# A change to a kernel

A Trainium2 kernel in raw Bass. Each change is traced through the code before it is run; then its result is given, and at the end why.

## The inputs

From the reference program:

~~~python
kernel_name = 'mk_seq_postln_d2_jaxref_r4_2f2ebc'
~~~

The reference program's inputs, by name, type and shape:

~~~text
L0_attn_x: float32 [8, 512, 256]
L0_attn_past_kv: float32 [16, 16, 16]
L0_attn_W_qkv: float32 [256, 768]
L0_attn_gn_weight: float32 [16]
L0_attn_gn_bias: float32 [16]
L0_ffn_W_fc: float32 [1024, 256]
L0_ffn_ln_w: float32 [1024]
L0_ffn_ln_b: float32 [1024]
L0_ffn_W_proj: float32 [256, 1024]
L1_attn_Wq: float32 [256, 256]
L1_attn_Wk: float32 [256, 256]
L1_attn_Wv: float32 [256, 256]
L1_attn_lambda_params: float32 [4]
L1_attn_g1: float32 [256]
L1_attn_g2: float32 [16]
L1_attn_g3: float32 [256]
L1_attn_W1: float32 [256, 256]
L1_attn_W2: float32 [256, 256]
L1_ffn_w_router: float32 [256, 8]
L1_ffn_wi: float32 [8, 256, 1024]
L1_ffn_wo: float32 [8, 1024, 256]
~~~

## The kernel

This version passes the check below. Parts that the changes do not touch are left out, as marked.

~~~python
from contextlib import ExitStack
import numpy as np
import concourse.bass as bass
from concourse import mybir
F32 = mybir.dt.float32
F32R = mybir.dt.float32r
BF16 = mybir.dt.bfloat16
I32 = mybir.dt.int32
U32 = mybir.dt.uint32
ALU = mybir.AluOpType
ACT = mybir.ActivationFunctionType
AX = mybir.AxisListType
P = 128
BATCH, SEQ, DIM = 8, 512, 256
# ... lines 15 to 17 left out
KD = DIM // P
HEADS, HD = 16, 16
HPK = P // HD
HID = 1024
NH = HID // P
# ... lines 23 to 29 left out
GROUPS = UNIT // P
HALF = 64
RING = 3
RUN = 4
ROWS4 = DIM // RUN
EXPERTS, CAP, TOPK, MGROUPS = 8, 160, 2, 2
TPG = TILES // MGROUPS
ROWS = MGROUPS * CAP
# ... lines 38 to 40 left out
SPARE = CAP - P
PAIRS = TOPK * TPG
def constant_table(names, of_them):
# ... lines 44 to 61 left out
    parts["first"] = np.tile(EXPERTS - np.arange(EXPERTS), (P, 1))
    parts["firsthalf"] = (p % HD < HD // 2).astype(np.float64)[:, None]
    parts["sums"] = np.stack([(p // 32 % 2 == k) / (32.0 * HID) for k in range(2)], 1)
    parts["rmseps"] = np.full((P, 1), RMS_EPS)
    parts["minushalf"] = np.full((P, HEADS), -0.5)
    parts["slots"] = np.tile(np.arange(CAP) + 1, (P, 1))
# ... lines 68 to 77 left out
LAYER0_CONSTS = ("block", "decay", "qdecay", "kdecay", "tiledecay", "even", "odd")
# ... lines 79 to 81 left out
class Signal:
    def __init__(self, net, ctx, name, head=0):
        self.sem = ctx.enter_context(net.nc.semaphore(name))
        self.head = head
        net.signals.append(self.sem)
        if head:
            net.nc.sync.sem_inc(self.sem, head)
    def after(self, count):
        return count + self.head
class Steps:
    def __init__(self, sem):
        self.sem, self.base, self.k = sem, 0, 0
# ... lines 94 to 102 left out
class Net:
    def __init__(self, nc, ctx, args):
        self.nc, self.args, self.ctx = nc, args, ctx
        self.sb = lambda name, shape, dt=F32: ctx.enter_context(nc.sbuf_tensor(name, shape, dt))
        self.passed = ctx.enter_context(nc.semaphore("passed"))
        self.passed_act = ctx.enter_context(nc.semaphore("passed_act"))
        self.passed_pool = ctx.enter_context(nc.semaphore("passed_pool"))
# ... lines 110 to 128 left out
        self.projections = ExitStack()
        self.room = self.att_res[:, :, :].rearrange("p a d -> p (a d)")
        self.wqkvT = self.room[:, 0:KD * 3 * DIM].rearrange("p (k n) -> p k n", k=KD)
        self.layer0 = ExitStack()
        early = lambda name, shape, dt=F32: self.layer0.enter_context(nc.sbuf_tensor(name, shape, dt))
# ... lines 134 to 136 left out
        self.wfcT = early("wfcT", [P, KD, HID], F32R)
# ... lines 138 to 140 left out
        self.signals = []
        self.par_in, self.g_in, self.wr_in = (Signal(self, ctx, n) for n in ("par_in", "g_in", "wr_in"))
        self.signals = []
        self.gnw, self.gnb = early("gnw", [P, KD]), early("gnb", [P, KD])
        self.w0_in, self.gn_in = Signal(self, ctx, "w0_in"), Signal(self, ctx, "gn_in")
        self.u0, self.u1 = early("u0", [P, DIM]), early("u1", [P, DIM])
def retention(net, ctx):
    nc, a = net.nc, net.args
    def sb(name, shape, dt=F32):
        return ctx.enter_context(nc.sbuf_tensor("r_" + name, shape, dt))
# ... lines 151 to 157 stand in the diff
    rT, yT, square = sb("rT", [P, KD, SEQ]), sb("yT", [P, KD, SEQ]), sb("square", [P, P])
    xin = [sb(f"xin{i}", [P, DIM]) for i in range(4)]
    two = range(2)
# ... lines 161 to 191 left out
    xT_ready = sig("xT_ready")
# ... lines 193 to 216 left out
    mv_ready = sig("mv_ready")
    rstd_ready = sig("rstd_ready")
# ... lines 219 to 225 stand in the diff
        with sp.Fori(0, BATCH) as b:
            for t in range(TPB):
# ... lines 228 to 232 left out
    def _(pool):
# ... lines 234 to 272 left out
    def _(act):
        def turn(b, t):
            act.wait_ge(x_turned.sem, x_turned.after(b * TPB + t + 1))
            nc.scalar.activation(xT[t % 2][:, :, :], pX.rearrange("p (k t) -> p k t", k=KD), ACT.Copy)\
                .then_inc(xT_ready.sem, 1)
        def take(b, t):
# ... lines 279 to 281 left out
            nc.scalar.activation(qT[t][:, :, :], pQ, ACT.Copy).then_inc(q_copied.sem, 1)
            nc.scalar.activation(qEO[t][:, :, 0, :], pQ, ACT.Copy, scale=net.table["even"])
            nc.scalar.activation(qEO[t][:, :, 1, :], pQ, ACT.Copy, scale=net.table["odd"])
            heads = pV.rearrange("p (g two e) -> p g two e", two=2, e=HD)
            for odd, half in enumerate((vE, vO)):
                nc.scalar.activation(half[t][:, :].rearrange("p (g two e) -> p g two e", two=2, e=HD)[:, :, odd, :],
                                     heads[:, :, odd, :], ACT.Copy)
            nc.scalar.activation(v[t][:, :], pV, ACT.Copy).then_inc(qv_taken.sem, 1)
        def result(b, t):
# ... lines 291 to 295 left out
            for k in range(KD):
                nc.scalar.activation(rT[:, k, t * P:(t + 1) * P], pR[:, k, :], ACT.Copy, accum_out=gst[:, 0, t, k:k + 1])
# ... lines 298 to 310 left out
        def batch(b, before):
# ... lines 312 to 314 left out
            for t in range(TPB):
# ... lines 316 to 319 left out
                if t == 1 and before:
# ... lines 321 to 323 left out
                elif before:
# ... lines 325 to 332 left out
    def _(pe):
        pe.wait_ge(w_in.sem, w_in.after(32))
        def turn(b, t):
            i = b * TPB + t
            pe.wait_ge(x_in[t].sem, x_in[t].after((b + 1) * 16))
            if t:
                pe.wait_ge(xT_ready.sem, xT_ready.after(i))
# ... lines 340 to 346 left out
        def project(b, t):
            i = b * TPB + t
            first = isinstance(b, int) and t == 0
            pe.wait_ge(xT_ready.sem, xT_ready.after(i + 1))
            if not first:
# ... lines 352 to 359 left out
            if not first:
# ... lines 361 to 367 left out
        def scores(b, t, before):
# ... lines 369 to 372 left out
            if before and t in (0, TPB - 1):
# ... lines 374 to 387 left out
        def carry_in(b, t, turned):
            i = b * TPB + t
            pe.wait_ge(xT_ready.sem, xT_ready.after(turned))
# ... lines 391 to 394 left out
            for half in range(KD):
                pe.matmul(pR[:, half, :], pkv[:, half, :], qT[t][:, half, :],
                          start=(half == 0), stop=False, skip_group_check=True)
            if t:
                pe.wait_ge(state_ready.sem, state_ready.after(b * (TPB - 1) + t))
                pe.wait_ge(qS_ready.sem, qS_ready.after(i + 1))
                for half in range(KD):
                    pe.matmul(pR[:, half, :], state[t % 2][:, half, :], qS[t][:, half, :],
                              start=False, stop=False, skip_group_check=True)
        def mix(b, t):
            i = b * TPB + t
            pe.wait_ge(s_taken.sem, s_taken.after(4 * i + 4))
            for g in range(4):
                half = g // 2
                for r in range(4):
                    rows = slice(32 * r, 32 * r + 32)
                    cols = slice(half * P + 32 * r, half * P + 32 * r + 32)
                    mm = pe.matmul(pR[rows, half, :], (vE, vO)[g % 2][t][:, cols], prob[t % 2][:, r, g, :],
                                   start=False, stop=(g == 3), skip_group_check=True)
# ... lines 414 to 436 left out
        def batch(b, before):
# ... lines 438 to 440 left out
            for t in range(TPB):
# ... lines 442 to 445 left out
                if t == 1 and before:
                    totals(b - 1)
                last = (b, t - 1) if t else (b - 1, TPB - 1) if before else None
                if last:
                    carry_in(*last, b * TPB + min(t + 3, TPB))
                scores(b, t, before)
# ... lines 452 to 456 left out
                if t >= 2 and before:
# ... lines 458 to 468 left out
    def _(dve):
        steps = Steps(dve_step.sem)
        dve.wait_ge(w_in.sem, w_in.after(32))
# ... lines 472 to 517 left out
        def group_var(b):
# ... lines 519 to 526 left out
            dve.tensor_tensor(var, ex2, var, ALU.subtract).then_inc(gvar_ready.sem, 1)
        def group_affine(b):
# ... lines 529 to 536 left out
            dve.tensor_tensor(shift, gnb[:, :], tmp, ALU.subtract).then_inc(affine.sem, 1)
# ... lines 538 to 549 left out
        def norm_rows(b, t):
            i = b * TPB + t
            dve.wait_ge(rstd_ready.sem, rstd_ready.after(i + 1))
            dve.tensor_scalar(flat(i), y1[t][:, :], mv[:, t, 0:1], rstd[:, t:t + 1], ALU.subtract, ALU.mult)
        def batch(b, before):
            take(b, 0)
            for t in range(TPB):
                if t + 1 < TPB:
                    take(b, t + 1)
                if t == 1 and before:
                    group_var(b - 1)
                decay(b, t)
                if t == 1 and before:
# ... lines 563 to 566 left out
                if t >= 2 and before:
# ... lines 568 to 571 left out
            if before:
# ... lines 573 to 585 left out
def rstd_of(pool, steps, out, var, eps, net, scale=1.0):
# ... lines 587 to 602 left out
class Phase:
    def __init__(self, net, ctx, prefix):
        self.net, self.ctx, self.prefix = net, ctx, prefix
    def sb(self, name, shape, dt=F32):
        return self.ctx.enter_context(self.net.nc.sbuf_tensor(f"{self.prefix}_{name}", shape, dt))
# ... lines 608 to 614 stand in the diff
    raw_fc = ph.sb("raw_fc", [P, NH, DIM])
    raw_pj = ph.sb("raw_pj", [P, KD, HID])
# ... lines 617 to 628 left out
    sums, total, quant, turned, taken, step = (ph.sig(n) for n in ("sums", "total", "quant", "turned", "taken", "step"))
    banks = []
    for n in range(5):
        dst = net.wqkvT[:, :, n * DIM:(n + 1) * DIM] if n < 3 else (net.w1T, net.w2T)[n - 3][:, :, :]
        banks.append(([(sq[n], m, k) for k in range(KD) for m in range(KD)], dst))
    SQUARES = len(banks)
    for k in range(KD):
        for c in range(0, NH, 4):
            banks.append(([(raw_fc, c + j, k) for j in range(4)], net.wfcT[:, k, c * P:(c + 4) * P]))
    for c in range(0, NH, 2):
        banks.append(([(raw_pj, m, c + j) for j in range(2) for m in range(KD)],
# ... lines 640 to 646 left out
    nc.all_engine_barrier()
    block = ctx.enter_context(nc.Block())
    @block.sync
    def _(sp):
# ... lines 651 to 653 left out
        for n, name in ((1, "Wk"), (2, "Wv")):
            rows = a["L1_attn_" + name].rearrange("(a i b) n -> i a b n" if n < 2 else "(b a i) n -> i a b n", i=RUN, a=HEADS // RUN)
            for i in range(RUN):
                first = i % 2 * ROWS4
                sp.dma_start(sq[n][first:first + ROWS4, i // 2, :], rows[i]).then_inc(sq_in.sem, 16)
# ... lines 659 to 679 left out
    def _(act):
        for n in range(SQUARES):
            dst = banks[n][1]
            act.wait_ge(turned.sem, turned.after(n + 1))
            nc.scalar.activation(dst, shaped(bank_of(n), dst), ACT.Copy).then_inc(taken_act.sem, 1)
    @block.vector
    def _(dve):
        steps = Steps(step.sem)
# ... lines 688 to 694 left out
        n = float(HID * DIM)
# ... lines 696 to 701 left out
        for j, raw in enumerate((raw_fc, raw_pj)):
            flat = raw[:, :, :].rearrange("p c n -> p (c n)")
# ... lines 704 to 708 left out
        for n in range(SQUARES, len(banks)):
            dst = banks[n][1]
            dve.wait_ge(turned.sem, turned.after(n + 1))
# ... lines 712 to 723 left out
    def _(pe):
# ... lines 725 to 727 left out
        for n, (blocks, _) in enumerate(banks):
# ... lines 729 to 738 left out
            for j, (src, row, col) in enumerate(blocks):
                mm = pe.transpose(bank_of(n)[:, j, :], src[:, row, col * P:(col + 1) * P], net.table["ident"])
            mm.then_inc(turned.sem, 1)
# ... lines 742 to 746 left out
def ternary_ffn(net, ctx):
    nc = net.nc
    ph = Phase(net, ctx, "f")
    two, four = range(2), range(4)
# ... lines 751 to 763 left out
    turned, xh_ready, xl_ready = (ph.sig(n) for n in ("turned", "xh_ready", "xl_ready"))
    up_made, gelued, high, split, squared = ph.sig("up_made"), ph.sig("gelued", 2), ph.sig("high"), ph.sig("split", NH), ph.sig("squared")
    down_made, y_taken = ph.sig("down_made", 4), ph.sig("y_taken", 2 * TPB)
    summed, sums_kept, sums_made, sums_taken = ph.sig("summed", 2), ph.sig("sums_kept"), ph.sig("sums_made"), ph.sig("sums_taken")
# ... lines 768 to 774 stand in the diff
        sp.wait_ge(zero_ready.sem, zero_ready.after(1))
        y_rows = net.y_dram.rearrange("(q a p) d -> q p a d", p=P, q=4)
# ... lines 777 to 781 left out
    def _(pe):
        def turn(b, k):
# ... lines 784 to 786 left out
            mm.then_inc(turned.sem, 1)
# ... lines 788 to 797 left out
        def down(b, c):
# ... lines 799 to 802 left out
            for t in range(TPB):
                out, cols = pY[b % 2][t // 2][:, t % 2, :], slice(t * P, (t + 1) * P)
                pe.matmul(out, gh[c % 4][:, cols], net.wpjT[:, c, :], start=(c == 0 and t % 2 == 0), stop=False, skip_group_check=True)
                mm = pe.matmul(out, gl[c % 4][:, cols], net.wpjT[:, c, :], start=False, stop=(c == NH - 1), skip_group_check=True)
# ... lines 807 to 840 left out
    def _(act):
        def take(b, k):
            act.wait_ge(turned.sem, turned.after(2 * b + k + 1))
            nc.scalar.activation(xh[b % 2][:, k, :], pX[:, :], ACT.Copy).then_inc(xh_ready.sem, 1)
# ... lines 845 to 850 left out
        def high_part(b, c):
# ... lines 852 to 854 left out
            nc.scalar.activation(gh[c % 4][:, :], g[c][:, :], ACT.Copy, scale=net.lnw[:, c:c + 1]).then_inc(high.sem, 1)
        def square(b, c):
            nc.scalar.activation(gg[c][:, :], g[c][:, :], ACT.Square).then_inc(squared.sem, 1)
        def keep_sums(b):
            act.wait_ge(summed.sem, summed.after(2 * b + 2))
            nc.scalar.activation(strips[:, :], pS[:, :], ACT.Copy).then_inc(sums_kept.sem, 1)
# ... lines 861 to 876 left out
    def _(pool):
# ... lines 878 to 895 left out
    def _(dve):
        steps = Steps(step.sem)
        dve.memset(zero_row[:, :], 0.0).then_inc(zero_ready.sem, 1)
        def low(b, k):
            dve.wait_ge(xh_ready.sem, xh_ready.after(2 * b + k + 1))
            dve.tensor_tensor(xl[b % 2][:, k, :], pX[:, :], xh[b % 2][:, k, :], ALU.subtract).then_inc(xl_ready.sem, 1)
        def low_part(b, c):
            n = NH * b + c
            dve.wait_ge(high.sem, high.after(n + 1))
            dve.wait_ge(down_made.sem, down_made.after(n + 1 - 4))
            dve.scalar_tensor_tensor(out=gl[c % 4][:, :], in0=g[c][:, :], scalar=net.lnw[:, c:c + 1], in1=gh[c % 4][:, :],
                                     op0=ALU.mult, op1=ALU.subtract).then_inc(split.sem, 1)
# ... lines 908 to 911 left out
        def moments(b):
# ... lines 913 to 919 left out
            dve.tensor_tensor(var[:, :], both[:, :, 1], var[:, :], ALU.subtract).then_inc(var_ready.sem, 1)
# ... lines 921 to 941 left out
        def norm(b):
            dve.wait_ge(yrs_ready.sem, yrs_ready.after(b + 1))
            for t in range(TPB):
                ins = dve.tensor_scalar(net.x_res[:, b * TPB + t, :], y[:, t, :], ymv[:, t, 0:1], yrs[:, t:t + 1], ALU.subtract, ALU.mult)
            ins.then_inc(steps.sem, 1)
            dve.wait_ge(steps.sem, steps.done(1))
        for k in range(KD):
            low(0, k)
        for b in range(BATCH + 1):
            for c in range(NH):
# ... lines 952 to 957 left out
                if b + 1 < BATCH and c in (3, 6):
                    low(b + 1, (c - 3) // 3)
# ... lines 960 to 968 left out
def attention_inputs(net, ctx):
    nc, a = net.nc, net.args
    ph = Phase(net, ctx, "q")
    two = range(2)
    held = lambda name, shape, dt=F32: net.projections.enter_context(nc.sbuf_tensor(name, shape, dt))
    net.ring = [held(f"t_ring{i}", [P, GROUPS * HEADS // RUN, HALF * RUN]) for i in range(RING)]
    net.q = [held(f"t_q{i}", [P, HEADS, HALF]) for i in two]
    own, net.signals = net.signals, []
    net.ring_zeroed = Signal(net, net.projections, "ring_zeroed")
    net.ring_in = [Signal(net, net.projections, f"ring_in{i}") for i in range(RING)]
    net.q_in = [Signal(net, net.projections, f"q_in{i}") for i in two]
    net.signals = own
# ... lines 981 to 991 left out
    pX = [ph.ps(f"pX{k}", [P, SEQ]) for k in range(KD)]
    pE = [ph.ps(f"pE{i}", [P, SEQ]) for i in range(4)]
    pV = [ph.ps(f"pV{i}", [P, SEQ]) for i in two]
    lam_ready, exp_lam = (ph.sig(n) for n in ("lam_ready", "exp_lam"))
    xn_ready, turned, xT_ready = (ph.sig(n, 1) for n in ("xn_ready", "turned", "xT_ready"))
    e_made, e_taken, v_made = ph.sig("e_made"), ph.sig("e_taken", 4), ph.sig("v_made")
    item_ready = ph.sig("item_ready", 6)
    stored = [ph.sig(f"stored{n}", 16) for n in range(3)]
# ... lines 1000 to 1006 stand in the diff
        for b in range(BATCH):
# ... lines 1008 to 1028 left out
    def _(act):
        def take(b, p):
            act.wait_ge(turned.sem, turned.after(b + 1))
            for k in range(KD):
                ins = nc.scalar.activation(xT[p][:, k, :], pX[k][:, :], ACT.Copy, scale=g1[:, k:k + 1])
            ins.then_inc(xT_ready.sem, 1)
        def body(b, p, before, behind):
# ... lines 1036 to 1040 left out
            if behind:
                take(b + 1, 1 - p)
        def clear(r, quarter):
            dst = net.ring[r][:, :, :].rearrange("p c n -> p (c n)")
            n = dst.shape[1] // 4
            nc.scalar.activation(dst[:, quarter * n:(quarter + 1) * n], nothing[:, :].broadcast_to([P, n]), ACT.Copy)\
# ... lines 1047 to 1060 left out
    def _(pe):
        def front(b, p):
            pe.wait_ge(xn_ready.sem, xn_ready.after(b + 1))
            if not (isinstance(b, int) and b == 0):
                pe.wait_ge(xT_ready.sem, xT_ready.after(b))
# ... lines 1066 to 1068 left out
            mm.then_inc(turned.sem, 1)
        def body(b, p, before, behind):
            pe.wait_ge(xT_ready.sem, xT_ready.after(b + 1))
            for n in range(ITEMS):
# ... lines 1073 to 1081 left out
                if n == 3 and behind:
# ... lines 1083 to 1086 left out
    def _(dve):
        steps = Steps(step.sem)
# ... lines 1089 to 1091 left out
        def norm(b, p):
            if not isinstance(b, int) or b >= 2:
                dve.wait_ge(turned.sem, turned.after(b - 1))
# ... lines 1095 to 1097 left out
            ins.then_inc(xn_ready.sem, 1)
        def body(b, p, before, behind):
            if behind:
                norm(b + 1, 1 - p)
            for n in range(ITEMS):
# ... lines 1103 to 1111 left out
                if n < 2:
                    ins = dve.tensor_scalar(res_q[:, n, :], rl[n % 2][:, :], 1.0, qscale[:, :], ALU.subtract, ALU.mult)
                for half in two if n >= 2 else ():
                    dst = res[n // KD][0:ROWS4, :, n % KD * 2 + half]
                    rows = slice(half * ROWS4, (half + 1) * ROWS4)
                    if n < 4:
                        ins = dve.tensor_scalar(dst, rl[n % 2][rows, :], 1.0, None, ALU.subtract)
# ... lines 1119 to 1124 left out
        dve.tensor_tensor(lmb[:, 0:1], lmb[:, 2:3], lmb[:, 3:4], ALU.subtract).then_inc(steps.sem, 1)
# ... lines 1126 to 1130 left out
        dve.tensor_tensor(lmb[:, 1:2], lmb[:, 1:2], lmb[:, 0:1], ALU.subtract).then_inc(steps.sem, 1)
# ... lines 1132 to 1135 left out
def load_queries(net, sp, m):
    for j in range(GROUPS):
        first = (m // 2 * GROUPS + j) * P + m % 2 * HALF
        src = net.q_dram.rearrange("(h e) t -> e h t", e=HD)[:, :, first:first + HALF]
        sp.dma_start(net.q[m % 2][j * HD:(j + 1) * HD, :, :], src).then_inc(net.q_in[m % 2].sem, 16)
def load_diagonal(net, sp, part, m, i):
    runs = HEADS // RUN
    for j in range(GROUPS):
        first = ((m // 2 * GROUPS + j) * P + m % 2 * HALF) * RUN
        src = net.kv_dram[part].rearrange("(a p) t -> p a t", p=HD)[:, :, first:first + HALF * RUN]
        sp.dma_start(net.ring[i % RING][j * HD:(j + 1) * HD, j * runs:(j + 1) * runs, :], src).then_inc(net.ring_in[i % RING].sem, 16)
# ... lines 1147 to 1150 left out
def per_token_attention(net, ctx):
    nc, a = net.nc, net.args
    ph = Phase(net, ctx, "t")
    two = range(2)
# ... lines 1155 to 1171 left out
        ph.sig(n, 4) for n in ("a_made", "a_taken", "t_made", "t_taken", "o_made", "o_taken", "u_made", "u_taken"))
    w_made, w_squared, w_scaled, summed = (ph.sig(n, 2) for n in ("w_made", "w_squared", "w_scaled", "summed"))
# ... lines 1174 to 1180 stand in the diff
        for m in range(1, CHUNKS):
            if m >= 2:
# ... lines 1183 to 1189 left out
    def _(pe):
# ... lines 1191 to 1253 left out
    def _(act):
        def take_scores(n):
            act.wait_ge(a_made.sem, a_made.after(n + 1))
            act.wait_ge(t_made.sem, t_made.after(n - 1))
            nc.scalar.activation(sc[n % 2][:, :, :], pA[n % 2][:, :, :], ACT.Copy).then_inc(a_taken.sem, 1)
        def take_mixes(n):
            act.wait_ge(o_made.sem, o_made.after(n + 1))
            act.wait_ge(u_made.sem, u_made.after(n - 1))
            nc.scalar.activation(mx[n % 2][:, :, :], pO[n % 2][:, :, :], ACT.Copy).then_inc(o_taken.sem, 1)
# ... lines 1263 to 1269 left out
        def square_rows(u, first):
            act.wait_ge(scaled.sem, scaled.after(u + 1))
            for j in range(first, first + 2):
# ... lines 1273 to 1276 left out
            if first + 2 == GROUPS:
# ... lines 1278 to 1294 left out
    def _(dve):
        steps = Steps(step.sem)
# ... lines 1297 to 1372 left out
def attention_mlp_and_route(net, ctx):
    nc, a = net.nc, net.args
    ph = Phase(net, ctx, "m")
    net.wi = [net.sb(f"wi{i}", [P, KD, HID]) for i in range(2)]
    net.wo = [net.sb(f"wo{i}", [P, NH, DIM]) for i in range(2)]
    own, net.signals = net.signals, []
# ... lines 1379 to 1384 stand in the diff
    ac = ph.sb("ac", [P, TPB, DIM])
    aT = ph.sb("aT", [P, KD, SEQ])
# ... lines 1387 to 1397 left out
    copied, turned, aT_ready = (ph.sig(n) for n in ("copied", "turned", "aT_ready"))
    h_made, gelued, y_made, y_taken = ph.sig("h_made"), ph.sig("gelued"), ph.sig("y_made", 2), ph.sig("y_taken", 2)
    s_ready, mv_ready, yrs_ready, xn_ready = (ph.sig(n) for n in ("s_ready", "mv_ready", "yrs_ready", "xn_ready"))
    z_turned, xT_ready, l_made, l_taken = ph.sig("z_turned", 2), ph.sig("xT_ready", 1), ph.sig("l_made", 1), ph.sig("l_taken", 1)
    step, pool_step = ph.sig("step"), ph.sig("pool_step")
    lg = net.lg
    pr, s8, tmp = ph.sb("pr", [P, TILES, EXPERTS]), ph.sb("s8", [P, TILES, EXPERTS]), ph.sb("tmp", [P, TILES, EXPERTS])
    m1 = ph.sb("m1", [P, TILES])
# ... lines 1406 to 1412 stand in the diff
    route, route_in = ph.sb("route", [P, CONSTS.shape[1] - KEPT]), ph.sig("route_in")
    slots, sources = (route[:, at - KEPT:at - KEPT + n] for at, n in (WHERE["slots"], WHERE["sources"]))
# ... lines 1415 to 1420 stand in the diff
        body(0, False, True)
        with eng.Fori(1, GB) as b:
# ... lines 1423 to 1425 left out
            if steps:
# ... lines 1427 to 1434 stand in the diff
            load_expert(net, sp, e, e)
# ... lines 1436 to 1442 left out
    def _(pool):
# ... lines 1444 to 1449 left out
        def body(b, before, behind):
            pool.wait_ge(mv_ready.sem, mv_ready.after(b + 1))
            rstd_of(pool, steps, yrs[:, :], ymv[:, :, 1], LN_EPS, net).then_inc(yrs_ready.sem, 1)
            if behind:
# ... lines 1454 to 1465 left out
    def _(pe):
        pe.wait_ge(net.wr_in.sem, net.wr_in.after(16))
        pe.wait_ge(tables_ready.sem, tables_ready.after(2))
        def turn(b):
# ... lines 1470 to 1475 left out
            mm.then_inc(turned.sem, 1)
# ... lines 1477 to 1493 left out
        def turn_x(b, k):
            if k == 0:
                pe.wait_ge(xn_ready.sem, xn_ready.after(b + 1))
            pe.wait_ge(xT_ready.sem, xT_ready.after(2 * b + k))
# ... lines 1498 to 1500 left out
        def logits(b):
            pe.wait_ge(xT_ready.sem, xT_ready.after(2 * b + 2))
# ... lines 1503 to 1509 left out
        def count(g, kept):
# ... lines 1511 to 1513 left out
            pe.matmul(pC, tri[:, :], chosen.rearrange("p n e -> p (n e)"), start=True, stop=False, skip_group_check=True)
            for n in range(PAIRS - 1):
                behind = PAIRS - 1 - n
                mm = pe.matmul(pC[:, (n + 1) * EXPERTS:], ones[:, :], chosen[:, n:n + 1, :].broadcast_to([P, behind, EXPERTS]),
                               start=False, stop=(behind == 1), skip_group_check=True)
            mm.then_inc(p_made.sem, 1)
        def ids(g):
            if g == 0:
                pe.wait_ge(xT_ready.sem, xT_ready.after(2 * BATCH))
            pe.wait_ge(given_ready.sem, given_ready.after(g + 1))
            for n in range(PAIRS):
# ... lines 1525 to 1532 stand in the diff
                turn_x(b - 1, 0)
            if behind:
                turn(b + 1)
            down(b)
            if before:
                turn_x(b - 1, 1)
            if behind:
                up(b + 1)
            if before:
# ... lines 1542 to 1554 left out
    def _(act):
        def copy(b):
            act.sem_inc(net.passed_act, 1)
            for t in range(TPB):
                att = net.att_res[:, bass.ds(b * TPB + t, 1), :].rearrange("p a d -> p (a d)")
                ins = nc.scalar.activation(ac[:, t, :], att, ACT.Copy)
            ins.then_inc(copied.sem, 1)
        def take(b):
            act.wait_ge(turned.sem, turned.after(b + 1))
            nc.scalar.activation(aT[:, :, :], pX[:, :, :], ACT.Copy).then_inc(aT_ready.sem, 1)
# ... lines 1565 to 1570 left out
        def take_x(b, k):
            act.wait_ge(z_turned.sem, z_turned.after(2 * b + k + 1))
            act.wait_ge(l_made.sem, l_made.after(b))
            nc.scalar.activation(xT[:, k, :], pZ[:, :], ACT.Copy).then_inc(xT_ready.sem, 1)
# ... lines 1575 to 1578 left out
        def body(b, before, behind):
            if behind:
                copy(b + 1)
            if before:
                take_x(b - 1, 0)
            if behind:
                take(b + 1)
            if before:
                take_x(b - 1, 1)
            if behind:
# ... lines 1589 to 1593 left out
        gelu(0)
        all_batches(act, body)
# ... lines 1596 to 1601 stand in the diff
        def rows(b):
            dve.wait_ge(s_ready.sem, s_ready.after(b + 1))
# ... lines 1604 to 1616 left out
        def norm(b):
            dve.wait_ge(yrs_ready.sem, yrs_ready.after(b + 1))
            dve.wait_ge(z_turned.sem, z_turned.after(2 * b))
            for t in range(TPB):
                ins = dve.tensor_scalar(xn[:, t, :], y[:, t, :], ymv[:, t, 0:1], yrs[:, t:t + 1], ALU.subtract, ALU.mult)
            ins.then_inc(xn_ready.sem, 1)
            for t in range(TPB):
                ins = dve.tensor_scalar(tile_of(net, b * TPB + t), y[:, t, :], ymv[:, t, 0:1], yrs[:, t:t + 1], ALU.subtract, ALU.mult)
# ... lines 1625 to 1629 left out
        def choose(g):
# ... lines 1631 to 1637 left out
            dve.tensor_tensor(lgg, lgg, each(m1g), ALU.subtract).then_inc(shifted.sem, 1)
# ... lines 1639 to 1645 left out
            first = net.table["first"].rearrange("p (a e) -> p a e", a=1).broadcast_to([P, TPG, EXPERTS])
            for k in range(TOPK):
# ... lines 1648 to 1650 left out
                dve.tensor_tensor(s8g, prg, each(gate), ALU.is_equal).then_inc(steps.sem, 1)
                dve.wait_ge(steps.sem, steps.done(1))
                dve.tensor_tensor(s8g, s8g, first, ALU.mult).then_inc(steps.sem, 1)
# ... lines 1654 to 1656 left out
                dve.tensor_tensor(chosen, s8g, each(m1g), ALU.is_equal).then_inc(steps.sem, 1)
# ... lines 1658 to 1662 left out
        def give(g):
            chosen = mask[:, g, :, :, :].rearrange("p k t (a e) -> p (k t) a e", a=1).broadcast_to([P, PAIRS, 3, EXPERTS])
            what = sources[:, g * PAIRS * 3:(g + 1) * PAIRS * 3].rearrange("p (n v a) -> p n v a", v=3, a=1)
            dve.wait_ge(mask_ready.sem, mask_ready.after(g + 1))
            dve.tensor_tensor(given[:, g, :, :, :], chosen, what.broadcast_to([P, PAIRS, 3, EXPERTS]), ALU.mult).then_inc(given_ready.sem, 1)
        def place(g):
            dve.wait_ge(p_made.sem, p_made.after(g + 1))
            dve.tensor_tensor(pos[:, :, :].rearrange("p n e -> p (n e)"), pC, mask[:, g, :, :, :].rearrange("p k t e -> p (k t e)"), ALU.mult)\
                .then_inc(p_taken.sem, 1)
            dve.wait_ge(p_taken.sem, p_taken.after(g + 1))
# ... lines 1673 to 1682 stand in the diff
            mine = slice(g * SPARE, (g + 1) * SPARE)
            each = [(pI[g][:, 24 * i:24 * i + 24].rearrange("p (v e) -> p e v", v=3), i) for i in two]
# ... lines 1685 to 1698 left out
        def body(b, before, behind):
            rows(b)
            norm(b)
            if before:
# ... lines 1703 to 1715 left out
        give(1)
        keep_ids(0)
# ... lines 1718 to 1723 stand in the diff
    sp.dma_start(net.wo[p][:, :, :], a["L1_ffn_wo"][bass.ds(e, 1), :, :].rearrange("a (k p) n -> p (a k) n", p=P)).then_inc(net.w_in[p].sem, 16)
def fetch_rows(net, pool, e, r):
# ... lines 1726 to 1729 left out
def experts(net, ctx):
    nc = net.nc
# ... lines 1732 to 1739 stand in the diff
    yo = [ph.sb(f"yo{i}", [P, 3, DIM]) for i in two]
    pX = [ph.ps(f"pX{k}", [P, ROWS]) for k in range(KD)]
    pH = [ph.ps(f"pH{i}", [P, ROWS]) for i in range(4)]
    pD = [ph.ps(f"pD{i}", [P, DIM]) for i in two]
# ... lines 1744 to 1750 stand in the diff
    def in_pairs(eng, body, steps=None, per=0):
        with eng.Fori(0, EXPERTS // 2 - 1) as i:
# ... lines 1753 to 1755 left out
                body(2 * i + p, p, True)
            if steps:
# ... lines 1758 to 1764 stand in the diff
        for e in range(2, EXPERTS):
            sp.wait_ge(d_made.sem, d_made.after(3 * (e - 1)))
            load_expert(net, sp, e, e % 2)
    @block.gpsimd
    def _(pool):
# ... lines 1770 to 1778 left out
        for e in range(EXPERTS):
            if e + 2 < EXPERTS:
                pool.wait_ge(turned.sem, turned.after(e + 1))
# ... lines 1782 to 1791 left out
    def _(pe):
        def front(e, p):
# ... lines 1794 to 1796 left out
            for k in range(KD):
                for r, (r0, n) in enumerate(RTILES):
# ... lines 1799 to 1805 stand in the diff
                    pe.wait_ge(h_split.sem, h_split.after(NH * e + c - 3))
                terms = [(w, x, k) for w, x in ((wih, xh), (wih, xl), (wil, xh)) for k in range(KD)]
                for j, (w, x, k) in enumerate(terms):
                    mm = pe.matmul(pH[c % 4][:, :], w[:, k, c * P:(c + 1) * P], x[p][:, k, :], start=(j == 0), stop=(j == len(terms) - 1))
# ... lines 1810 to 1816 stand in the diff
                    pe.wait_ge(d_act.sem, d_act.after(2 * e + 1))
                elif later(e, 1):
# ... lines 1819 to 1822 left out
                terms = [(h, w, c) for h, w in ((hh, woh), (hh, wol), (hl, woh)) for c in range(NH)]
                for j, (h, w, c) in enumerate(terms):
# ... lines 1825 to 1830 stand in the diff
        def wi_part(e, p):
            act.wait_ge(w_in[p].sem, w_in[p].after(16 * (e - p) + 32))
            if later(e, 1):
                act.wait_ge(h_made.sem, h_made.after(NH * e))
            nc.scalar.activation(wih[:, :, :], wi[p][:, :, :], ACT.Copy).then_inc(wi_high.sem, 1)
        def wo_part(e, p):
            if later(e, 1):
                act.wait_ge(d_made.sem, d_made.after(3 * e))
            nc.scalar.activation(woh[:, :, :], wo[p][:, :, :], ACT.Copy).then_inc(wo_high.sem, 1)
        def body(e, p, behind):
# ... lines 1841 to 1845 left out
            if behind:
                wi_part(e + 1, 1 - p)
            act.wait_ge(yo_free.sem, yo_free.after(e + 1 - 2))
            for r in (0, 2):
                n = DTILES[r][1]
                act.wait_ge(d_made.sem, d_made.after(3 * e + r + 1))
# ... lines 1852 to 1867 stand in the diff
            for k in range(KD):
                ins = dve.tensor_copy(xh[p][:, k, :], pX[k][:, :])
            ins.then_inc(step.sem, 1)
            dve.wait_ge(step.sem, step.after(e + 1))
            for k in range(KD):
                ins = dve.tensor_tensor(xl[p][:, k, :], pX[k][:, :], xh[p][:, k, :], ALU.subtract)
            ins.then_inc(x_split.sem, 1)
        def body(e, p, behind):
            for c in range(NH):
                dve.wait_ge(h_high.sem, h_high.after(NH * e + c + 1))
                dve.scalar_tensor_tensor(out=hl[:, c, :], in0=pH[c % 4][:, :], scalar=0.0, in1=hh[:, c, :],
                                         op0=ALU.max, op1=ALU.subtract).then_inc(h_split.sem, 1)
                if c == 3 and later(e, 1):
                    wo_part(e, p)
            if behind:
                front(e + 1, 1 - p)
                wi_part(e + 1, 1 - p)
# ... lines 1885 to 1892 stand in the diff
    nc = net.nc
    ph = Phase(net, ctx, "c")
# ... lines 1895 to 1899 left out
    stored = [ph.sig(f"stored{i}") for i in range(2)]
    ya_used, ymv_ready, yrs_ready, normed, step, pool_step = (
# ... lines 1902 to 1908 stand in the diff
        steps = Steps(pool_step.sem)
        for b in range(BATCH):
# ... lines 1911 to 1913 left out
    def _(dve):
        steps = Steps(step.sem)
# ... lines 1916 to 1935 left out
        def norm_rows(b):
# ... lines 1937 to 1939 left out
            for t in range(TPB):
                ins = dve.tensor_scalar(yo[b % 2][:, t, :], y[b % 2][:, t, :], ymv[b % 2][:, t, 0:1], yrs[b % 2][:, t, :], ALU.subtract, ALU.mult)
# ... lines 1942 to 1948 left out
    def _(sp):
# ... lines 1950 to 1960 left out
        for st in stored:
# ... lines 1962 to 1981 stand in the diff
            with ExitStack() as ctx:
                done = ctx.enter_context(nc.semaphore("shown"))
                block = ctx.enter_context(nc.Block())
                src = net.att_res if shown == "att" else net.x_res
                @block.sync
                def _(sp):
# ... lines 1988 to 2003 left out
~~~

## The check

Each version is built for the chip and then run in the instruction-level simulator with its race detector on. The run must end, and the outputs must be finite and agree with the reference within bounds. A version can fail by a data race, a semaphore race, a deadlock, NaN or inf, wrong values, a read of memory that it has not written, or a refusal by the build. The simulator fills memory that was never written with NaN and refuses most reads of bytes that still belong to an earlier tile.

## Change 1, to the kernel above

~~~diff
--- before.py
+++ after.py
@@ -151,7 +151,7 @@
     def ps(name, shape):
         return ctx.enter_context(nc.psum_tensor("r_" + name, shape, F32))
     def sig(name, head=0):
-        return Signal(net, ctx, "r_" + name, head)
+        return Signal(net, net.short, "r_" + name, head)
     w, pkv_raw, w_in = net.w, net.pkv_raw, net.w0_in
     pkv = sb("pkv", [P, KD, P])
     gnw, gnb, gn_in = net.gnw, net.gnb, net.gn_in
@@ -219,7 +219,6 @@
     pool_step = sig("pool_step")
     dve_step = sig("dve_step")
     x_rows = a["L0_attn_x"].rearrange("b (t p) d -> (b t) p d", p=P)
-    nc.all_engine_barrier()
     block = ctx.enter_context(nc.Block())
     @block.sync
     def _(sp):
@@ -608,7 +607,7 @@
     def ps(self, name, shape):
         return self.ctx.enter_context(self.net.nc.psum_tensor(f"{self.prefix}_{name}", shape, F32))
     def sig(self, name, head=0):
-        return Signal(self.net, self.ctx, f"{self.prefix}_{name}", head)
+        return Signal(self.net, self.net.short, f"{self.prefix}_{name}", head)
 def prepare(net, ctx):
     nc, a = net.nc, net.args
     ph = Phase(net, ctx, "w")
@@ -768,7 +767,6 @@
     var_ready, rs_ready, rows_ready, yrs_ready = (ph.sig(n) for n in ("var_ready", "rs_ready", "rows_ready", "yrs_ready"))
     q_rs_ready = ph.sig("q_rs_ready", 1)
     step, pool_step = ph.sig("step"), ph.sig("pool_step")
-    nc.all_engine_barrier()
     block = ctx.enter_context(nc.Block())
     @block.sync
     def _(sp):
@@ -1000,7 +998,6 @@
     step, nothing_ready = ph.sig("step"), ph.sig("nothing_ready")
     nothing = ph.sb("nothing", [P, 1])
     ITEMS = 3 * KD
-    nc.all_engine_barrier()
     block = ctx.enter_context(nc.Block())
     @block.sync
     def _(sp):
@@ -1174,7 +1171,6 @@
     root_ready, scaled, es_ready, er_ready, done = (ph.sig(n) for n in ("root_ready", "scaled", "es_ready", "er_ready", "done"))
     row_squared, step = ph.sig("row_squared"), ph.sig("step")
     att = net.att_res
-    nc.all_engine_barrier()
     block = ctx.enter_context(nc.Block())
     @block.sync
     def _(sp):
@@ -1379,6 +1375,9 @@
     net.w_in = [Signal(net, net.ctx, f"w_in{i}") for i in range(2)]
     net.xr = [net.sb(f"xr{i}", [P, 3, DIM]) for i in range(2)]
     net.x_in = [Signal(net, net.ctx, f"x_in{i}") for i in range(2)]
+    net.wih, net.wil = (net.sb(n, [P, KD, HID], F32R) for n in ("wih", "wil"))
+    net.woh, net.wol = (net.sb(n, [P, NH, DIM], F32R) for n in ("woh", "wol"))
+    net.w_split = Signal(net, net.ctx, "w_split")
     net.signals = own
     two = range(2)
     wr = net.wr
@@ -1406,7 +1405,7 @@
     big = [P, MGROUPS, TOPK, TPG, EXPERTS]
     mask, pos = ph.sb("mask", big, BF16), ph.sb("pos", [P, PAIRS, EXPERTS])
     posk = ph.sb("posk", [P, MGROUPS, PAIRS])
-    hot = [ph.sb(f"hot{g}", [P, PAIRS, CAP], BF16) for g in two]
+    hot = ph.sb("hot", [P, PAIRS, CAP], BF16)
     given = ph.sb("given", [P, MGROUPS, PAIRS, 3, EXPERTS], BF16)
     tri, ones = ph.sb("tri", [P, P], BF16), ph.sb("ones", [P, P], BF16)
     idf = ph.sb("idf", [P, 2, 2, EXPERTS])
@@ -1415,6 +1414,7 @@
     pI = [pZ, pX[:, 0, :]]
     shifted, exped, mask_ready, p_made, p_taken = (ph.sig(n) for n in ("shifted", "exped", "mask_ready", "p_made", "p_taken"))
     given_ready, hot_ready, ids_made, x_id_ready = (ph.sig(n) for n in ("given_ready", "hot_ready", "ids_made", "x_id_ready"))
+    w_high = ph.sig("w_high")
     x_kept, x_out, tables_ready = ph.sig("x_kept"), ph.sig("x_out"), ph.sig("tables_ready")
     GB = BATCH // MGROUPS
     def all_batches(eng, body, steps=None, per=0):
@@ -1427,8 +1427,7 @@
                 steps.leave(GB - 1)
         for b in range(GB, BATCH):
             body(b, True, b < BATCH - 1)
-    nc.all_engine_barrier()
-    block = ctx.enter_context(nc.Block())
+    block = ctx.enter_context(nc.Block(no_gpsimd_drain=True))
     @block.sync
     def _(sp):
         for e in range(2):
@@ -1525,8 +1524,8 @@
                 if n % 8 == 0:
                     pe.wait_ge(hot_ready.sem, hot_ready.after(4 * g + n // 8 + 1))
                 what = given[:, g, n, :, :].rearrange("p v e -> p (v e)")
-                pe.matmul(pI[g][:, 0:24], hot[g][:, n, 0:P], what, start=(n == 0), stop=(n == PAIRS - 1), skip_group_check=True)
-                mm = pe.matmul(pI[g][:, 24:48], hot[g][:, n, SPARE:CAP], what, start=False, stop=(n == PAIRS - 1), skip_group_check=True)
+                pe.matmul(pI[g][:, 0:24], hot[:, n, 0:P], what, start=(n == 0), stop=(n == PAIRS - 1), skip_group_check=True)
+                mm = pe.matmul(pI[g][:, 24:48], hot[:, n, SPARE:CAP], what, start=False, stop=(n == PAIRS - 1), skip_group_check=True)
             mm.then_inc(ids_made.sem, 1)
         def body(b, before, behind):
             if before:
@@ -1596,6 +1595,9 @@
         take_x(BATCH - 1, 0)
         take_x(BATCH - 1, 1)
         exp(1)
+        act.wait_ge(net.w_in[0].sem, net.w_in[0].after(32))
+        nc.scalar.activation(net.wih[:, :, :], net.wi[0][:, :, :], ACT.Copy).then_inc(w_high.sem, 1)
+        nc.scalar.activation(net.woh[:, :, :], net.wo[0][:, :, :], ACT.Copy).then_inc(w_high.sem, 1)
     @block.vector
     def _(dve):
         steps = Steps(step.sem)
@@ -1673,10 +1675,12 @@
             dve.tensor_reduce(posk[:, g, :], pos[:, :, :], AX.X, ALU.add).then_inc(steps.sem, 1)
             dve.wait_ge(steps.sem, steps.done(1))
         def one_hot(g):
+            if g:
+                dve.wait_ge(ids_made.sem, ids_made.after(g))
             numbers = slots.rearrange("p (a c) -> p a c", a=1).broadcast_to([P, 8, CAP])
             for q in range(4):
                 places = posk[:, g, 8 * q:8 * q + 8].rearrange("p (n a) -> p n a", a=1).broadcast_to([P, 8, CAP])
-                dve.tensor_tensor(hot[g][:, 8 * q:8 * q + 8, :], numbers, places, ALU.is_equal).then_inc(hot_ready.sem, 1)
+                dve.tensor_tensor(hot[:, 8 * q:8 * q + 8, :], numbers, places, ALU.is_equal).then_inc(hot_ready.sem, 1)
         def keep_ids(g):
             dve.wait_ge(ids_made.sem, ids_made.after(g + 1))
             last = slice(P - SPARE, P)
@@ -1718,6 +1722,9 @@
         place(1)
         one_hot(1)
         keep_ids(1)
+        for n, (low, raw, high) in enumerate(((net.wil, net.wi[0], net.wih), (net.wol, net.wo[0], net.woh))):
+            dve.wait_ge(w_high.sem, w_high.after(n + 1))
+            dve.tensor_tensor(low[:, :, :], raw[:, :, :], high[:, :, :], ALU.subtract).then_inc(net.w_split.sem, 1)
 def load_expert(net, sp, e, p):
     a = net.args
     sp.dma_start(net.wi[p][:, :, :], a["L1_ffn_wi"][bass.ds(e, 1), :, :].rearrange("a (k p) n -> p (a k) n", p=P)).then_inc(net.w_in[p].sem, 16)
@@ -1732,8 +1739,7 @@
     ph = Phase(net, ctx, "e")
     two = range(2)
     wi, wo, w_in = net.wi, net.wo, net.w_in
-    wih, wil = (ph.sb(n, [P, KD, HID], F32R) for n in ("wih", "wil"))
-    woh, wol = (ph.sb(n, [P, NH, DIM], F32R) for n in ("woh", "wol"))
+    wih, wil, woh, wol = net.wih, net.wil, net.woh, net.wol
     xr, x_in = net.xr, net.x_in
     xh, xl = ([ph.sb(f"{n}{i}", [P, KD, ROWS], F32R) for i in two] for n in ("xh", "xl"))
     hh, hl = (ph.sb(n, [P, NH, ROWS], F32R) for n in ("hh", "hl"))
@@ -1744,7 +1750,8 @@
     stored, yo_free = [ph.sig(f"stored{i}") for i in two], ph.sig("yo_free", 2)
     turned, x_split, h_made, h_high, h_split, d_made, d_act, d_dve = (
         ph.sig(n, 3) for n in ("turned", "x_split", "h_made", "h_high", "h_split", "d_made", "d_act", "d_dve"))
-    wi_high, wi_split, wo_high, wo_split, step = (ph.sig(n) for n in ("wi_high", "wi_split", "wo_high", "wo_split", "step"))
+    wi_high, wi_split, wo_high, wo_split = (ph.sig(n, 1) for n in ("wi_high", "wi_split", "wo_high", "wo_split"))
+    step = ph.sig("step")
     DTILES = RTILES
     def later(i, n):
         return not isinstance(i, int) or i >= n
@@ -1758,7 +1765,6 @@
                 steps.leave(EXPERTS // 2 - 1)
         body(EXPERTS - 2, 0, True)
         body(EXPERTS - 1, 1, False)
-    nc.all_engine_barrier()
     block = ctx.enter_context(nc.Block())
     @block.sync
     def _(sp):
@@ -1799,7 +1805,7 @@
                     mm = pe.transpose(pX[k][:, r0:r0 + n], xr[p][0:n, r, k * P:(k + 1) * P], net.table["ident"][0:n, 0:n])
             mm.then_inc(turned.sem, 1)
         def body(e, p, behind):
-            pe.wait_ge(wi_split.sem, wi_split.after(e + 1))
+            pe.wait_ge(wi_split.sem, wi_split.after(e))
             pe.wait_ge(x_split.sem, x_split.after(e + 1))
             for c in range(NH):
                 if later(e, 1) or c >= 4:
@@ -1810,7 +1816,7 @@
                 mm.then_inc(h_made.sem, 1)
             if behind:
                 front(e + 1, 1 - p)
-            pe.wait_ge(wo_split.sem, wo_split.after(e + 1))
+            pe.wait_ge(wo_split.sem, wo_split.after(e))
             pe.wait_ge(h_split.sem, h_split.after(NH * (e + 1)))
             for r, (c0, n) in enumerate(DTILES):
                 if r == 2:
@@ -1825,6 +1831,7 @@
                     mm = pe.matmul(pD[r % 2][0:n, :], h[:, c, c0:c0 + n], w[:, c, :], start=(j == 0), stop=(j == len(terms) - 1))
                 mm.then_inc(d_made.sem, 1)
         front(0, 0)
+        pe.wait_ge(net.w_split.sem, net.w_split.after(2))
         in_pairs(pe, body)
     @block.scalar
     def _(act):
@@ -1852,16 +1859,14 @@
                 nc.scalar.activation(yo[p][0:n, r, :], pD[0][0:n, :], ACT.Copy).then_inc(d_act.sem, 1)
             if behind:
                 wo_part(e + 1, 1 - p)
-        wi_part(0, 0)
-        wo_part(0, 0)
         in_pairs(act, body)
     @block.vector
     def _(dve):
         def wi_part(e, p):
-            dve.wait_ge(wi_high.sem, wi_high.after(e + 1))
+            dve.wait_ge(wi_high.sem, wi_high.after(e))
             dve.tensor_tensor(wil[:, :, :], wi[p][:, :, :], wih[:, :, :], ALU.subtract).then_inc(wi_split.sem, 1)
         def wo_part(e, p):
-            dve.wait_ge(wo_high.sem, wo_high.after(e + 1))
+            dve.wait_ge(wo_high.sem, wo_high.after(e))
             dve.tensor_tensor(wol[:, :, :], wo[p][:, :, :], woh[:, :, :], ALU.subtract).then_inc(wo_split.sem, 1)
         def front(e, p):
             dve.wait_ge(turned.sem, turned.after(e + 1))
@@ -1885,8 +1890,6 @@
             dve.wait_ge(yo_free.sem, yo_free.after(e + 1 - 2))
             dve.wait_ge(d_made.sem, d_made.after(3 * e + 2))
             dve.tensor_copy(yo[p][:, 1, :], pD[1][:, :]).then_inc(d_dve.sem, 1)
-        wi_part(0, 0)
-        wo_part(0, 0)
         front(0, 0)
         in_pairs(dve, body)
 def combine(net, ctx):
@@ -1902,7 +1905,6 @@
         ph.sig(n) for n in ("ya_used", "ymv_ready", "yrs_ready", "normed", "step", "pool_step"))
     out_rows = net.out.rearrange("b (t p) d -> b p t d", p=P)
     y_rows = net.y_dram.rearrange("(k b t p) d -> k b p t d", k=TOPK, b=BATCH, p=P)
-    nc.all_engine_barrier()
     block = ctx.enter_context(nc.Block())
     @block.gpsimd
     def _(pool):
@@ -1962,20 +1964,32 @@
             sp.wait_ge(st.sem, st.after(16 * BATCH // 2))
 PHASES = [prepare, retention, ternary_ffn, attention_inputs, per_token_attention, attention_mlp_and_route, experts, combine]
 FINAL = True
+def neighbours(numbers):
+    runs = []
+    for n in sorted(numbers):
+        if runs and runs[-1][1] == n:
+            runs[-1][1] = n + 1
+        else:
+            runs.append([n, n + 1])
+    return runs
 def program(nc, args, out, phases=len(PHASES), shown=False):
     with ExitStack() as whole:
         net = Net(nc, whole, args)
         net.out = out
+        before = ExitStack()
         for phase in PHASES[:phases]:
-            net.signals = []
+            net.signals, net.short = [], ExitStack()
             with ExitStack() as ctx:
                 phase(net, ctx)
             if phase is ternary_ffn:
                 net.layer0.close()
             if phase is per_token_attention:
                 net.projections.close()
-            for sem in net.signals:
-                nc.sync.sem_clear(sem)
+            before.close()
+            before = net.short
+            for first, behind in neighbours(sem.num for sem in net.signals):
+                nc.sync.sem_clear(range(first, behind))
+        before.close()
         net.layer0.close()
         net.projections.close()
         if shown:
~~~

### Trace

1. Hunks in order.
 - `sig` in retention and in `Phase`: signals now live in `net.short`.
 - `nc.all_engine_barrier()` goes from retention, ternary_ffn, attention_inputs, per_token_attention, attention_mlp_and_route, experts and combine. The printed one in `prepare` stays.
 - attention_mlp_and_route gains `net.wih`, `net.wil`, `net.woh`, `net.wol` and `net.w_split`. `hot` becomes one buffer, `w_high` is new, and the Block gets `no_gpsimd_drain=True`.
 - PE `ids` reads the single `hot`. ACT and DVE split expert 0's weights at their tails. `one_hot` gains a wait.
 - experts: the split buffers come from `net`. `wi_high, wi_split, wo_high, wo_split` get head 1, their waits drop by one, the starting `wi_part(0, 0)`/`wo_part(0, 0)` go, and PE waits on `w_split`.
 - program: deferred release of signals, and clears by range.

2. Lifetime of the signals. With phases N, N+1, N+2: after block N, `before.close()` frees N-1's numbers, `before = net.short` holds N's, and sync clears N's. Phase N+1 allocates while N's numbers are held, so its engines cannot touch a number being cleared. N+2 may reuse N's numbers. Sync executed those clears before its part of block N+1, and the join at that block's end precedes any use in N+2. This rests on Block exit joining the engines. The `no_gpsimd_drain` argument implies exit work, but the exit itself is not printed and the Trainium skill does not say.

3. Does `neighbours` cover everything? For numbers 4,5,6,9: 4 gives [4,5], 5 extends to [4,6], 6 to [4,7], and 9 opens [9,10]. The ranges are 4..6 and 9. Only numbers in `net.signals` are included, so held signals are not swept up.

4. Signals outside `net.short`: `ring_zeroed`, three `ring_in` and two `q_in` are in `net.projections`, which closes right after per_token_attention. They are kept out of attention_inputs' list by `own, net.signals = net.signals, []`. If per_token_attention adds them to its clear list, mlp could receive those numbers while sync's clear is still unordered with ACT or PE. The lines that would add them, and the allocator's choice of number, are not printed. This stays an open risk, not a finding.

5. Heads without a barrier: `net.nc.sync.sem_inc(self.sem, head)` may now run after other engines enter a block. Can a body increment stand in for a head? In experts, PE at e=0, c=1 waits for `h_split` ≥ 3+0+1-3 = 1. The head gives 3, but one DVE increment would also give 1. Before that loop PE waits for `wi_split.after(0)` = 1. DVE's first `wi_split` increment needs `wi_high` ≥ 2, which ACT gives only after `h_made.after(8)`, so that wait is met by the head alone. Sync issues that head after the `h_split`, `h_made` and `d_made` heads, so all of them precede PE's loop.

6. The same question for `turned`: DVE's `front(0, 0)` waits for 3+1 = 4, and PE has given one, so the head is needed. `x_split` ≥ 4 likewise. In ternary_ffn `low_part` at n=0 waits for `down_made` ≥ 4+1-4 = 1. PE's `down` needs the split made after this wait, so only the head can meet it. Late heads delay waits and never let a consumer pass its producer in these cases. Where pairs of waits are left out, nothing can be said.

7. Single `hot`, [P,32,160] bf16 = 10240 B per partition. For g=0 DVE writes four parts and `hot_ready` reaches 4. PE waits 1,2,3,4 at n=0,8,16,24, and its last matmul gives `ids_made` 1. For g=1 DVE waits for `ids_made.after(1)` = 1 before overwriting, and matmuls complete in program order, so every read of `hot` is done. PE then waits 5..8. A deadlock? PE's ids(0) needs only xT_ready for 2*BATCH, `given_ready` 1 and `hot_ready` ≤ 4. `keep_ids(0)` already waited for the same value before `one_hot(1)`, so no cycle is added.

8. Expert 0's split. Sync loads wi[0] and wo[0] with 16 each on `w_in[0]`, and ACT waits for 32: full count, both landed. ACT writes wih (`w_high` 1) and woh (2). DVE waits 1 then 2, subtracts, and raises `w_split` to 2. The DVE reads of wi[0] are covered transitively. PE waits for `w_split` ≥ 2 before `in_pairs`. `w_split` is made while `net.signals` is the swapped list, so it is not cleared. Operands are SBUF and of the same dtypes as before, hence legal.

9. Experts counts. e=1: ACT's wi_part waits for `w_in[1]` 32 and h_made.after(8), overwrites wih, and raises wi_high to 1+1 = 2. DVE waits for after(1) = 2, raises wi_split to 2, and PE waits for after(1) = 2. e=7: seven real increments plus head give 8, and the wait is 8. `wo_high`/`wo_split` match; DVE's wo_part runs at c == 3 for e ≥ 1, and inside the loop at e=0 also, because `later` is true for a non-integer e.

10. That last point needs correction: if body(0) ran in the Fori with symbolic e, DVE's wo_part(0) would wait for wo_high ≥ 1 and redo wol. The passing code would then already make `wo_split` one ahead. `in_pairs` prints `Fori(0, EXPERTS // 2 - 1)` and `body(2 * i + p, p, True)`, and leaves out three lines. If the redo did happen, an extra `wo_split` increment would let e=1's wait for `wo_split` pass early in both versions, but PE's next wait, for `h_split`, still holds it. The count shifts equally in old and new.

11. Reuse of raw weights: sync reloads wi[0] for e=2 after `d_made.after(3)`, past PE's expert 0, which follows `w_split`. DVE's reads of wi[0] and wo[0] are therefore done.

12. Pool without drain: its last visible work feeds DVE through `yrs_ready`, or fetches rows with `fetch_rows`, which experts also calls. The index storage must thus outlive the phase. The row data arrive on `x_in`, on `net.ctx` and uncleared.

13. Space: the four split buffers take 4 × 8192 = 32768 B, less 10240 for `hot`, so mlp grows by 22528 B. The total cannot be formed. Experts is unchanged, and combine carries 32 KiB more after its predecessor's large tiles are freed. Semaphores of two phases coexist, tens each.

14. Weighing: every printed count closes. The riskiest new access is ACT's early write of `net.wih`, closed by `net.w_in[0].after(32)` before it and `net.w_split.after(2)` at its reader. The remaining danger is a semaphore race over `net.projections` numbers or unseen head waits. The forecast is a pass with moderate confidence.

Verdict before the run: it passes the check (chance of passing: 66 in 100).

### Result

The version failed with a semaphore race.

~~~text
SemaphoreRace: DVE (I-4743) increments semaphore 190:q_xn_ready from 2 to 3 and is not ordered after PE (I-4555)'s wait for it >= 2, which can be met by SP (I-4272) (incremented it to 1) and also by this update: on hardware the wait may pass after either.
~~~

## Trying a fix

The message concerns `xn_ready` of attention_inputs, made with head 1. SP's `sem_inc` takes it to 1, DVE's `norm(0)` to 2 and `norm(1)` to 3. PE's `front(0)` waits for `xn_ready.after(1)` = 2. `norm` waits for `turned` only from b = 2, so DVE's second increment follows neither PE's wait nor SP's head. With a late head, DVE's two increments alone make 2. Removing that phase's `nc.all_engine_barrier()` set this off; steps 5 and 6 tested other signals. A repair has to order every head before any increment from a block. The same gap stands in every phase that lost its barrier. One uncleared counter, raised by sync behind the heads and awaited by the four other engines, closes them all without joining those engines again.

~~~diff
--- before.py
+++ after.py
@@ -108,4 +108,5 @@
         self.passed_act = ctx.enter_context(nc.semaphore("passed_act"))
         self.passed_pool = ctx.enter_context(nc.semaphore("passed_pool"))
+        self.started, self.starts = ctx.enter_context(nc.semaphore("started")), 0
         self.x_res = self.sb("x_res", [P, TILES, DIM])
         self.w1T = self.sb("w1T", [P, KD, DIM])
@@ -145,4 +146,10 @@
         self.w0_in, self.gn_in = Signal(self, ctx, "w0_in"), Signal(self, ctx, "gn_in")
         self.u0, self.u1 = early("u0", [P, DIM]), early("u1", [P, DIM])
+def begin(net):
+    nc = net.nc
+    net.starts += 1
+    nc.sync.sem_inc(net.started, 1)
+    for eng in (nc.tensor, nc.vector, nc.scalar, nc.gpsimd):
+        eng.wait_ge(net.started, net.starts)
 def retention(net, ctx):
     nc, a = net.nc, net.args
@@ -220,4 +227,5 @@
     dve_step = sig("dve_step")
     x_rows = a["L0_attn_x"].rearrange("b (t p) d -> (b t) p d", p=P)
+    begin(net)
     block = ctx.enter_context(nc.Block())
     @block.sync
@@ -767,4 +775,5 @@
     var_ready, rs_ready, rows_ready, yrs_ready = (ph.sig(n) for n in ("var_ready", "rs_ready", "rows_ready", "yrs_ready"))
     q_rs_ready = ph.sig("q_rs_ready", 1)
+    begin(net)
     step, pool_step = ph.sig("step"), ph.sig("pool_step")
     block = ctx.enter_context(nc.Block())
@@ -999,4 +1008,5 @@
     nothing = ph.sb("nothing", [P, 1])
     ITEMS = 3 * KD
+    begin(net)
     block = ctx.enter_context(nc.Block())
     @block.sync
@@ -1171,4 +1181,5 @@
     root_ready, scaled, es_ready, er_ready, done = (ph.sig(n) for n in ("root_ready", "scaled", "es_ready", "er_ready", "done"))
     row_squared, step = ph.sig("row_squared"), ph.sig("step")
+    begin(net)
     att = net.att_res
     block = ctx.enter_context(nc.Block())
@@ -1428,4 +1439,5 @@
         for b in range(GB, BATCH):
             body(b, True, b < BATCH - 1)
+    begin(net)
     block = ctx.enter_context(nc.Block(no_gpsimd_drain=True))
     @block.sync
@@ -1766,4 +1778,5 @@
         body(EXPERTS - 2, 0, True)
         body(EXPERTS - 1, 1, False)
+    begin(net)
     block = ctx.enter_context(nc.Block())
     @block.sync
@@ -1904,4 +1917,5 @@
     ya_used, ymv_ready, yrs_ready, normed, step, pool_step = (
         ph.sig(n) for n in ("ya_used", "ymv_ready", "yrs_ready", "normed", "step", "pool_step"))
+    begin(net)
     out_rows = net.out.rearrange("b (t p) d -> b p t d", p=P)
     y_rows = net.y_dram.rearrange("(k b t p) d -> k b p t d", k=TOPK, b=BATCH, p=P)
~~~

SP issues the heads and then raises `started`, so each engine's increments follow them; the second DVE increment is then ordered after both updates that PE's wait counted. `started` runs 1 to 7 and is raised by SP alone, so its own later increments follow the counted ones. Sync waits for nothing here, so no cycle arises. The risks are one more semaphore, and a hazard across phases that the first stop hid. A pass is likely. Chance of passing: 77 in 100.

The patched version passed the check.

The run confirms that ordering the heads before the blocks clears the reported race and that nothing else then fails; the patched version was not run on a chip. It adds more order than that race needs: all four other engines wait for SP at seven phase starts, so none may enter a block ahead of it. "The same gap stands in every phase that lost its barrier" guesses at left-out lines: combine prints no head. "A repair has to order every head before any increment from a block" is too strict: ordering DVE's second increment after PE's wait would also remove the reported race. No run tested the other six `begin` calls alone.

## Why change 1 failed

An increment that a wait did not count, and by which the wait can also be met, must be ordered after that wait or after the increments it counted. Before the change the barrier in attention_inputs put SP's head before every body. Without it, DVE's guard `if not isinstance(b, int) or b >= 2:` left two increments free.

By the code's arithmetic only the checker objects to this wait: the head supplies at most 1 of the 2, so `norm(0)` has always finished when PE passes. For this wait the patch therefore supplies the order that the check asks for and mends no wrong value.

The trace in hindsight. Steps 5 and 6 are where the fault was missed: what they say of their own cases is not shown false, but they cover too few. Step 5 asked the right question, "Can a body increment stand in for a head?", but tested it only in experts. Step 6 added ternary_ffn and concluded "Late heads delay waits and never let a consumer pass its producer in these cases". That speaks to data safety, while the check also fails a wait that unordered increments can meet in more than one way.

attention_inputs was never visited, although step 1 listed its lost barrier. Its printed lines were enough: the tuple of `ph.sig(n, 1)`, the guard in `norm` and the wait in `front`.

Step 14 named "unseen head waits" as a danger, yet this wait was printed. Its claim that "every printed count closes" was therefore unsupported, since the counts of attention_inputs had not been checked.

To carry over. When a barrier between setup increments and a block is removed, take every semaphore that has both kinds of increment, and every wait on it, not only the first. Check that each increment the wait does not count is ordered after the wait, or after the increments it counts, the head among them. Harmless data order does not answer that question for the race check.
